# A change to a kernel

A Trainium2 kernel in raw Bass. Each change is traced through the code before it is run; then its result is given, and at the end why.

## The inputs

The reference program's inputs, by name, type and shape:

~~~text
x: float32 [16, 56, 256]
ctx_1024: float32 [16, 1500, 128]
mask_BxS2_bf1: bool [16, 1500]
L0_xattn_Wq: float32 [256, 2048]
L0_xattn_Wk: float32 [128, 1024]
L0_xattn_Wv: float32 [128, 1024]
L0_xattn_Wo: float32 [2048, 256]
L0_ffn_factors: float32 [8, 256, 256]
L0_ffn_bias: float32 [256]
L1_xattn_Wq: float32 [256, 2048]
L1_xattn_Wk: float32 [128, 2048]
L1_xattn_Wv: float32 [128, 2048]
L1_xattn_Wo: float32 [2048, 256]
L1_xattn_gq: float32 [128]
L1_xattn_gk: float32 [128]
L1_ffn_w_router: float32 [256, 16]
L1_ffn_we1: float32 [16, 256, 128]
L1_ffn_we3: float32 [16, 256, 128]
L1_ffn_we2: float32 [16, 128, 256]
L1_ffn_ws1: float32 [256, 512]
L1_ffn_ws3: float32 [256, 512]
L1_ffn_ws2: float32 [512, 256]
~~~

## The kernel

This version passes the check below. Parts that the changes do not touch are left out, as marked.

~~~python
import collections
import itertools
from collections import namedtuple
from contextlib import ExitStack
import concourse.bass as bass
from concourse import mybir
F32 = mybir.dt.float32
F32R = mybir.dt.float32r
BF16 = mybir.dt.bfloat16
U8 = mybir.dt.uint8
ALU = mybir.AluOpType
ACT = mybir.ActivationFunctionType
AX = mybir.AxisListType
B, QS, D = 16, 56, 256
S, C = 1500, 128
H, HD, G0 = 16, 128, 8
KT, NT = 125, 12
QW, HALF = H * QS, H * QS // 2
TT, NTT = 112, 8
KC = D // 128
# ... lines 21 to 36 left out
def plan():
    made = collections.Counter()
    def add(kind, b):
# ... lines 40 to 58 left out
ORDER = [("S", 0, 0), ("S", 0, 1), ("S", 1, 0), ("S", 1, 1), ("D", 0, 0), ("D", 0, 1), ("-", 0, 0)]
ORDER += [("S", t, half) for t in range(2, NT) for half in range(2)]
assert len(ORDER) % 3 == 0
def need(eng, sem, value):
    if isinstance(value, int) and value <= 0:
        return
    eng.wait_ge(sem, value)
def layer_norm_vector(dve, m, s):
# ... lines 67 to 72 left out
    dve.tensor_scalar(m.vareps[:, :], m.meanvar[:, :, 1], LN_EPS, None, ALU.add).then_inc(s.ln_var, 1)
    dve.wait_ge(s.ln_std, 1)
    dve.reciprocal(m.rstd[:, :], m.std[:, :]).then_inc(s.ln_rstd, 1)
    dve.wait_ge(s.ln_rstd, 1)
    for j in range(NTT):
        dve.tensor_scalar(m.xn[:, j, :], m.x[:, j, :], m.meanvar[:, j, 0:1], m.rstd[:, j:j + 1],
                          ALU.subtract, ALU.mult).then_inc(s.xn, 1)
def layer_norm_scalar(act, m, s):
    act.wait_ge(s.ln_var, 1)
    act.activation(m.std[:, :], m.vareps[:, :], ACT.Sqrt).then_inc(s.ln_std, 1)
# ... lines 83 to 93 left out
PRE_RING = [job for job in PRE if job[0] not in "MT"]
PRE_SIDE = [job for job in PRE if job[0] in "MT"]
NPRE = 5
def copied_by(job):
    kind, half, i = job
# ... lines 99 to 101 left out
def before_attention(nc, m, a, tag, sem):
    s = semaphores(sem, tag, LN_SEMAPHORES + ["ld_x", "ld_mask", "ld_const", "ld_ident", "ld_w0", "ld_wq0", "ld_wq1", "ld_wq2", "ld_wq3", "ld_w1", "ld_land", "ld_nat", "const", "ready",
                 "on_act", "on_dve", "f_hi", "g_hi", "x_hi", "mcount", "ctx_hi", "q_hi", "ctx_lo", "kept",
                 "side_pe", "side_dve"])
    with ExitStack() as ctx:
        sb = lambda n, sh, dt: ctx.enter_context(nc.sbuf_tensor(f"{tag}_{n}", sh, dt))
        bk = [ctx.enter_context(nc.psum_tensor(f"{tag}_bk{i}", [128, 512], F32)) for i in range(NPRE)]
# ... lines 109 to 114 left out
        xn = lambda j: xn_most[:, j, :] if j < 6 else xn_rest[:, j - 6, :]
# ... lines 116 to 119 left out
        vareps, std, rstd = sb("vareps", [TT, NTT], F32), sb("std", [TT, NTT], F32), sb("rstd", [TT, NTT], F32)
# ... lines 121 to 132 left out
        def _(sp):
# ... lines 134 to 142 left out
            sp.wait_ge(s.ready, 8)
# ... lines 144 to 151 left out
        def _(act):
            def root(half):
                four = slice(4 * half, 4 * half + 4)
                act.wait_ge(s.ln_var, half + 1)
                act.activation(std[:, four], vareps[:, four], ACT.Sqrt).then_inc(s.ln_std, 1)
            for job in PRE_RING:
# ... lines 158 to 163 left out
                if job == ("q", 0, 6):
                    act.wait_ge(s.ld_land, 16)
                    act.activation(m.chi0[:, :], m.land[:, :], ACT.Copy).then_inc(s.ctx_hi, 1)
                if job == ("q", 1, 0):
                    act.wait_ge(s.on_act, copied(("q", 0, 14)))
                    act.wait_ge(s.on_dve, copied(("q", 0, 15)))
                    act.activation(m.qhi0[:, :], q_first, ACT.Copy).then_inc(s.q_hi, 1)
                if job == ("q", 1, 5):
                    act.wait_ge(s.ld_nat, 16)
                    act.wait_ge(s.ready, PRE_RING.index(("turn", 1, 1)) + 1)
                    act.activation(m.xq[:, :, :].bitcast(F32R), nat[:, :, :], ACT.Copy).then_inc(s.kept, 1)
                if kind == "fold":
                    act.wait_ge(s.ready, n)
                    act.activation(pair(fold_hi, i), bank[:, :], ACT.Copy, scale=SCALE).then_inc(s.f_hi, 1)
                elif kind == "gram":
                    act.wait_ge(s.ready, n)
                    act.activation(m.norm_hi[:, 512 * i:512 * i + 512], bank[:, :], ACT.Copy).then_inc(s.g_hi, 1)
                elif kind == "turn":
                    act.wait_ge(s.ready, n)
                    act.activation(xhi[:, i, half_of(half)], bank[:, 0:HALF], ACT.Copy).then_inc(s.x_hi, 1)
                elif kind == "q" and copied_by(job) == "act":
                    act.wait_ge(s.ready, n)
                    act.activation(q_rows(half, i), bank[:, 0:HALF].rearrange("p (b q) -> p b q", q=QS), ACT.Copy).then_inc(s.on_act, 1)
        @block.gpsimd
        def _(pool):
            for i in range(NLOW):
                pool.wait_ge(s.ctx_hi, 1)
                cols = slice(S // NLOW * i, S // NLOW * (i + 1))
                pool.tensor_tensor(m.clo0[:, cols], m.land[:, cols], m.chi0[:, cols].bitcast(F32), ALU.subtract).then_inc(s.ctx_lo, 1)
            pool.wait_ge(s.q_hi, 1)
            pool.tensor_tensor(m.qlo0[:, :], q_first, m.qhi0[:, :].bitcast(F32), ALU.subtract).then_inc(s.kept, 1)
        @block.vector
        def _(dve):
            def norm_sums(half):
# ... lines 198 to 203 left out
                four = slice(4 * half, 4 * half + 4)
                dve.wait_ge(s.ln_aggr, 4 * half + 4)
                dve.tensor_scalar(vareps[:, four], meanvar[:, four, 1], LN_EPS, None, ALU.add).then_inc(s.ln_var, 1)
            def norm_rows(half):
                four = slice(4 * half, 4 * half + 4)
                dve.wait_ge(s.ln_std, half + 1)
                dve.reciprocal(rstd[:, four], std[:, four]).then_inc(s.ln_rstd, 1)
                dve.wait_ge(s.ln_rstd, half + 1)
                for j in range(4 * half, 4 * half + 4):
                    dve.tensor_scalar(xn(j), m.x[:, j, :], meanvar[:, j, 0:1], rstd[:, j:j + 1],
                                      ALU.subtract, ALU.mult).then_inc(s.xn, 1)
            def side_job(job):
# ... lines 216 to 218 left out
                if kind == "M":
                    t, cols = i // 2, half_of(i % 2)
                    bias = m.mask_bias[:, 0, t:t + 1]
                    if t == 0:
                        dve.wait_ge(s.const, 4)
                        dve.tensor_scalar(m.top[:, cols], bank[0:KT, 0:HALF], bias, None, ALU.add).then_inc(s.side_dve, 1)
                    else:
                        dve.wait_ge(s.side_dve, n - 1)
                        dve.scalar_tensor_tensor(m.top[:, cols], bank[0:KT, 0:HALF], bias, m.top[:, cols], ALU.add, ALU.max).then_inc(s.side_dve, 1)
# ... lines 228 to 240 left out
            for job in PRE:
# ... lines 242 to 257 left out
                if job == ("gram", 0, 1):
                    dve.wait_ge(s.ld_mask, 16)
                    dve.tensor_scalar(m.mask_bias[:, :, :], masku[:, :, :], MASKED, -MASKED, ALU.mult, ALU.add).then_inc(s.const, 1)
                    dve.tensor_copy(maskf[:, :, :], masku[:, :, :]).then_inc(s.mcount, 1)
                    dve.wait_ge(s.mcount, 1)
                    dve.tensor_reduce(msum[:, :], maskf[:, :, :], AX.X, ALU.add).then_inc(s.mcount, 1)
                if copied_by(job) != "dve":
                    continue
                dve.wait_ge(s.ready, n)
                if kind == "fold":
                    dve.wait_ge(s.f_hi, i + 1)
                    dve.scalar_tensor_tensor(pair(fold_lo, i), bank[:, :], SCALE, pair(fold_hi, i).bitcast(F32),
                                             ALU.mult, ALU.subtract).then_inc(s.on_dve, 1)
                elif kind == "gram":
                    dve.wait_ge(s.g_hi, i + 1)
                    cols = slice(512 * i, 512 * i + 512)
                    dve.tensor_tensor(m.norm_lo[:, cols], bank[:, :], m.norm_hi[:, cols].bitcast(F32),
                                      ALU.subtract).then_inc(s.on_dve, 1)
                elif kind == "valid":
                    dve.tensor_scalar(m.valid[:, :], bank[:, 0:B], 1.0, None, ALU.min).then_inc(s.on_dve, 1)
                elif kind == "turn":
                    dve.wait_ge(s.x_hi, 2 * half + i + 1)
                    dve.tensor_tensor(xlo[:, i, half_of(half)], bank[:, 0:HALF], xhi[:, i, half_of(half)].bitcast(F32),
                                      ALU.subtract).then_inc(s.on_dve, 1)
# ... lines 282 to 284 left out
        def _(pe):
# ... lines 286 to 302 left out
            for job in PRE:
# ... lines 304 to 309 left out
                if n >= NPRE:
                    old = PRE_RING[n - NPRE]
                    pe.wait_ge(s.on_act if copied_by(old) == "act" else s.on_dve, copied(old))
# ... lines 313 to 328 left out
                elif kind == "turn":
                    pe.wait_ge(s.ld_ident, 16)
                    pe.wait_ge(s.xn, 4 * half + 4)
# ... lines 332 to 342 left out
                last.then_inc(s.ready, 1)
# ... lines 344 to 350 left out
def first_attention(nc, m, a, tag, sem):
# ... lines 352 to 356 left out
    with ExitStack() as ctx:
        sb = lambda n, sh, dt: ctx.enter_context(nc.sbuf_tensor(f"{tag}_{n}", sh, dt))
# ... lines 359 to 380 left out
        def wait_bank(pe, b, kind, t, half):
            at = ORDER.index((kind, t, half)) - 3
            while True:
                if at < 0:
                    b, at = b - 1, at + len(ORDER)
# ... lines 386 to 417 left out
        def _(act):
            def query_high(b):
                need(act, s.scores, 2 * NT * (b - 1))
                act.activation(qhi[b % 2][:, :], m.qs[:, b, :, :].rearrange("p h q -> p (h q)"), ACT.Copy).then_inc(s.q_hi, 1)
            def context_high(b, part):
# ... lines 423 to 427 left out
                act.activation(chi[b % 2][:, cols], land[:, cols], ACT.Copy).then_inc(s.ctx_hi, 1)
            def nat_high(b):
                act.wait_ge((s.ld_nat0, s.ld_nat1)[b % 2], 16 * ((b + 1) // 2))
                act.wait_ge(s.side_dve, number(last_of(b - 1, "NA"), "MTNA"))
                act.activation(xq[:, :, :].bitcast(F32R), nat[b % 2][:, :, :], ACT.Copy).then_inc(s.nat_hi, 1)
# ... lines 433 to 441 left out
            def norms_out(b):
                act.wait_ge(s.sum_dve, NBLK * (b + 1))
                act.wait_ge(s.sum_act, NBLK_A * (b + 1))
                act.activation(m.rk[:, b, :, :], msq[:, :, :], ACT.Copy, bias=RMS_EPS, scale=1.0 / HD).then_inc(s.rk_pre, 1)
            def exp(b, t):
# ... lines 447 to 451 left out
                for i in range(2):
                    act.wait_ge(s.scores, 2 * (NT * b + t) + i + 1)
                    act.activation(P[t % NP][:, HALF * i:HALF * i + HALF], bank_of("S", t, i)[0:KT, 0:HALF], ACT.Exp,
                                   bias=m.mask_bias[:, b, t:t + 1]).then_inc(s.probs, 1)
            def values_out(b):
                act.wait_ge(s.pv, NT * b + NT)
                dst = m.qs[:, b, :, :].rearrange("p (a h) q -> p a (h q)", a=2)
                act.activation(dst, psO[:, :, 0:HALF], ACT.Copy, scale=m.valid[:, b:b + 1]).then_inc(s.o_raw, 1)
            def sums_out(b, half):
                act.wait_ge(s.den, 2 * b + half + 1)
                need(act, s.o_done, 2 * b)
                act.activation(den[:, half, :], bank_of("D", 0, half)[:, 0:HALF], ACT.Copy).then_inc(s.den_out, 1)
# ... lines 464 to 467 left out
            for b in range(B):
                for t in range(NT):
# ... lines 470 to 481 left out
                    for n in STEP_JOBS[b, t]:
                        if JOBS[n].kind == "A":
                            add_up(n)
                        if JOBS[n].kind == "V":
                            i = JOBS[n].i
                            act.wait_ge(s.side_pe, n + 1)
                            act.activation(m.vo[:, 2 * i:2 * i + 2, :], side[n % 3][:, :], ACT.Copy).then_inc(s.side_act, 1)
# ... lines 489 to 495 left out
        def _(pool):
            def context_low(b, i):
                pool.wait_ge(s.ctx_hi, 2 * b - 1 if i == 0 else 2 * b)
                cols = slice(S // NLOW * i, S // NLOW * (i + 1))
                pool.tensor_tensor(clo[b % 2][:, cols], land[:, cols], chi[b % 2][:, cols].bitcast(F32),
                                   ALU.subtract).then_inc(s.ctx_lo, 1)
            def query_low(b):
# ... lines 503 to 505 left out
                pool.tensor_tensor(qlo[b % 2][:, :], m.qs[:, b, :, :].rearrange("p h q -> p (h q)"),
                                   qhi[b % 2][:, :].bitcast(F32), ALU.subtract).then_inc(s.q_lo, 1)
            def add(b, t):
                pool.wait_ge(s.probs, 2 * (NT * b + t + 1))
                if t == 1:
                    need(pool, s.den, 2 * b)
                    pool.tensor_tensor(acc[:, :], P[0][:, :], P[1][:, :], ALU.add).then_inc(s.acc, 1)
                else:
                    pool.wait_ge(s.acc, (NT - 1) * b + t - 1)
                    pool.tensor_tensor(acc[:, :], acc[:, :], P[t % NP][:, :], ALU.add).then_inc(s.acc, 1)
            def halve(n):
                buf = prod[(number(n, "N") - 1) % NPROD]
                pool.wait_ge(s.side_dve, number(n, "MTNA"))
                pool.tensor_tensor(buf[:, :, 0:C // 2], buf[:, :, 0:C // 2], buf[:, :, C // 2:C], ALU.add).then_inc(s.half_sum, 1)
# ... lines 520 to 531 left out
            for b in range(B):
                for t in range(NT):
                    if t == 10 and b + 1 < B:
                        make_shift(b + 1)
                    if t > 0:
                        add(b, t)
# ... lines 538 to 550 left out
        def _(dve):
            def keep_max(n):
# ... lines 553 to 555 left out
                bias = m.mask_bias[:, b, t:t + 1]
                dve.wait_ge(s.side_pe, n + 1)
                if t == 0:
                    dve.tensor_scalar(top[:, cols], bank, bias, None, ALU.add).then_inc(s.side_dve, 1)
                else:
                    dve.wait_ge(s.side_dve, number(job_at("M", b, JOBS[n].i - 2), "MTNA"))
                    dve.scalar_tensor_tensor(top[:, cols], bank, bias, top[:, cols], ALU.add, ALU.max).then_inc(s.side_dve, 1)
# ... lines 563 to 568 left out
            def twice_less_high(b):
                need(dve, s.nat_hi, b)
                dve.scalar_tensor_tensor(xq[:, :, :].bitcast(F32), nat[b % 2][:, :, :], 2.0, xq[:, :, :].bitcast(F32),
                                         ALU.mult, ALU.subtract).then_inc(s.xq, 1)
            def multiply(n):
                kind, b, i = JOBS[n]
                at = number(n, kind) - 1
                if n == first_of(b, "N"):
                    dve.wait_ge(s.xq, b + 1)
                if kind == "N":
                    need(dve, s.sum_dve, at + 1 - NPROD)
                    to, (t, g) = prod[at % NPROD], BLOCKS_N[i]
                else:
                    need(dve, s.sum_act, at + 1 - NPROD_ACT)
                    to, (t, g) = prod_act[at % NPROD_ACT], BLOCKS_A[i]
# ... lines 584 to 586 left out
                dve.tensor_tensor(to[:, :, :], bank, xt.unsqueeze(1).to_broadcast([KT, 4, C]),
                                  ALU.mult).then_inc(s.side_dve, 1)
            def add_up(b, i):
                (t, g), at = BLOCKS_N[i], NBLK * b + i
                if i == 0:
                    need(dve, s.rk_pre, b)
                dve.wait_ge(s.half_sum, at + 1)
                dve.tensor_reduce(msq[:, t, 4 * g:4 * g + 4], prod[at % NPROD][:, :, 0:C // 2], AX.X, ALU.add).then_inc(s.sum_dve, 1)
            def invert(b, j):
                dve.wait_ge(s.den_out, 2 * b + j // 4 + 1)
                part = den[:, j // 4, TT * (j % 4):TT * (j % 4) + TT]
                dve.reciprocal(part, part).then_inc(s.inv, 1)
# ... lines 599 to 610 left out
            for b in range(B):
                for t in range(NT):
# ... lines 613 to 615 left out
                    for at, n in enumerate(jobs):
                        side_job(n)
                        if at == 3 and b > 0 and 2 <= t < 2 + QBLK:
                            invert(b - 1, t - 2)
                    if b == B - 1 and 2 <= t < 2 + QBLK and len(jobs) < 4:
                        invert(b - 1, t - 2)
# ... lines 622 to 624 left out
            for j in range(QBLK):
                invert(B - 1, j)
        @block.tensor
        def _(pe):
# ... lines 629 to 651 left out
            def sums(b, half):
                pe.wait_ge(s.acc, (NT - 1) * (b + 1))
                wait_bank(pe, b + 1, "D", 0, half)
                pe.matmul(bank_of("D", 0, half)[:, 0:HALF], m.ones[0:KT, :], acc[:, HALF * half:HALF * half + HALF],
                          start=True, stop=True).then_inc(s.den, 1)
            def side_job(n):
# ... lines 658 to 675 left out
                elif kind == "V":
                    pe.wait_ge(s.ld_wv, 16)
                    pe.wait_ge(s.ld_wo, 16)
                    for c in range(2):
                        last = pe.matmul(bank[:, D * c:D * c + D], m.wvT[:, i, :], m.vo[:, 2 * i + c, :], start=True, stop=True)
# ... lines 681 to 709 left out
def second_attention(nc, m, a, tag, sem):
# ... lines 711 to 714 left out
    with ExitStack() as ctx:
        sb = lambda n, sh, dt: ctx.enter_context(nc.sbuf_tensor(f"{tag}_{n}", sh, dt))
# ... lines 717 to 749 left out
        def _(act):
            def high_parts(b, par):
                need(act, s.ld_land, 16 * b)
                need(act, s.scores, NT * (b - 1))
                act.activation(chi[par][:, :], land[:, :], ACT.Copy).then_inc(s.ctx_hi, 1)
                act.activation(qhi[par][:, :], m.qs[:, bass.ds(b, 1), :, :].rearrange("p o h q -> p (o h q)"),
                               ACT.Copy).then_inc(s.q_hi, 1)
# ... lines 757 to 764 left out
            def values_out(b):
                act.wait_ge(s.pv, NT * b + NT)
                dst = m.qs[:, bass.ds(b, 1), :, :].rearrange("p o (a h) q -> p (o a) (h q)", a=2)
                act.activation(dst, psO[:, :, 0:HALF], ACT.Copy).then_inc(s.o_raw, 1)
# ... lines 769 to 777 left out
            def keep_fold(i):
                act.wait_ge(s.fold_pe, i + 1)
                act.activation(fold_rows(i), fold_bank(i), ACT.Copy).then_inc(s.fold_act, 1)
# ... lines 781 to 788 left out
            for i in range(KC):
                act.wait_ge(s.y_pe, i + 1)
                act.activation(land[:, HALF * i:HALF * i + HALF], slots[:, 0, i, 0:HALF], ACT.Copy).then_inc(s.y_act, 1)
        @block.gpsimd
        def _(pool):
            def low_parts(b, par):
                pool.wait_ge(s.ctx_hi, b + 1)
                pool.tensor_tensor(clo[par][:, :], land[:, :], chi[par][:, :].bitcast(F32), ALU.subtract).then_inc(s.ctx_lo, 1)
            def add(b, par, t):
                pool.wait_ge(s.probs, NT * b + t + 1)
                if t == 1:
                    need(pool, s.den, b)
                    pool.tensor_tensor(acc[:, :], P[0][:, :], P[1][:, :], ALU.add).then_inc(s.acc, 1)
                else:
                    pool.wait_ge(s.acc, (NT - 1) * b + t - 1)
                    pool.tensor_tensor(acc[:, :], acc[:, :], P[t % NP][:, :], ALU.add).then_inc(s.acc, 1)
            def body(b, par, nxt, nxt2):
                for t in range(NT):
                    if t > 0:
                        add(b, par, t)
# ... lines 809 to 813 left out
        def _(dve):
            def scale_scores(b, par, t):
# ... lines 816 to 818 left out
                rk = m.rk[:, bass.ds(b, 1), t, :].rearrange("p o (a h) -> p (o a) h", a=2).unsqueeze(3)
                dve.tensor_tensor(scaled[t % 2][:, :].rearrange("p (a h q) -> p a h q", a=2, q=QS), src,
                                  rk.to_broadcast([KT, 2, H // 2, QS]), ALU.mult).then_inc(s.scaled, 1)
            def query_low(b, par):
                dve.wait_ge(s.q_hi, b + 1)
                dve.tensor_tensor(qlo[par][:, :], m.qs[:, bass.ds(b, 1), :, :].rearrange("p o h q -> p (o h q)"),
                                  qhi[par][:, :].bitcast(F32), ALU.subtract).then_inc(s.q_lo, 1)
            def invert(b):
                dve.wait_ge(s.den, b + 1)
                need(dve, s.o_done, 2 * b)
                for half in range(2):
                    dve.reciprocal(inv[:, half, :], norm_banks[:, half, 0:HALF]).then_inc(s.inv, 1)
# ... lines 831 to 836 left out
            def body(b, par, nxt, nxt2):
                start = isinstance(b, int) and b == 0
                for t in range(NT):
                    for bt, tt in tile_ahead(LAG, b, t):
                        scale_scores(bt, bt % 2, tt)
                    if t == 0 and not start:
                        invert(b - 1)
# ... lines 844 to 858 left out
            invert(B - 1)
            normalise(B - 1)
        @block.tensor
        def _(pe):
# ... lines 863 to 909 left out
            def fold(i):
# ... lines 911 to 913 left out
                for c in range(2):
                    last = pe.matmul(fold_bank(i)[:, D * c:D * c + D], m.wvT1[:, 2 * i + c, :], m.vo[:, 2 * i + c, :], start=True, stop=True)
# ... lines 916 to 923 left out
                for half in range(2):
                    scores_half(0, 0, t, half)
            for i in range(5, 8):
                fold(i)
            batches(pe, body)
            pe.wait_ge(s.scaled, NT * B)
            pe.wait_ge(s.o_done, B)
            values_fold(0, range(0, 4))
            sums(B - 1)
            values_fold(0, range(4, H)).then_inc(s.y_pe, 1)
# ... lines 934 to 947 stand in the diff
    MID += [("r", 1, h)] if h < H else []
    MID += [("k", 1, h - 1)] if h >= 1 else []
RING = [job for job in MID if job[0] not in ("ms", "ya")]
NRING = 7
NWQ = 4
# ... lines 953 to 959 stand in the diff
def layer_norm_half_vector(dve, m, s, half):
    tiles = range(4 * half, 4 * half + 4)
    for j in tiles:
        dve.bn_stats(m.stats[:, j, :], m.x[:, j, :]).then_inc(s.ln_stats, 1)
    for j in tiles:
        dve.wait_ge(s.ln_stats, j + 1)
        dve.bn_aggr(m.meanvar[:, j, :], m.stats[:, j, :]).then_inc(s.ln_aggr, 1)
    four = slice(4 * half, 4 * half + 4)
    dve.wait_ge(s.ln_aggr, 4 * half + 4)
    dve.tensor_scalar(m.vareps[:, four], m.meanvar[:, four, 1], LN_EPS, None, ALU.add).then_inc(s.ln_var, 1)
    dve.wait_ge(s.ln_std, half + 1)
    dve.reciprocal(m.rstd[:, four], m.std[:, four]).then_inc(s.ln_rstd, 1)
    dve.wait_ge(s.ln_rstd, half + 1)
    for j in tiles:
        dve.tensor_scalar(m.xn[:, j, :], m.x[:, j, :], m.meanvar[:, j, 0:1], m.rstd[:, j:j + 1],
                          ALU.subtract, ALU.mult).then_inc(s.xn, 1)
def layer_norm_half_scalar(act, m, s, half):
    four = slice(4 * half, 4 * half + 4)
    act.wait_ge(s.ln_var, half + 1)
    act.activation(m.std[:, four], m.vareps[:, four], ACT.Sqrt).then_inc(s.ln_std, 1)
def between_layers(nc, m, a, tag, sem):
# ... lines 981 to 987 stand in the diff
        yT = m.xnT
        fac = sb("fac", [128, KC, RANK, D], F32)
        fsum = sb("fsum", [128, KC, D], F32)
        bias = sb("bias", [TT, D], F32)
        wq = fac[:, :, :, :].rearrange("p k r d -> p k (r d)")
        wqh = [sb(f"wqh{i}", [128, KC, HD], F32R) for i in range(NWQ)]
        wql = [sb(f"wql{i}", [128, KC, HD], F32R) for i in range(NWQ)]
        xhi, xlo = sb("xhi", [128, KC, QW], F32R), sb("xlo", [128, KC, QW], F32R)
        wkT = sb("wkT", [HD, H, C], F32)
        gains = sb("gains", [HD, 2], F32)
        gain = sb("gain", [HD, 1], F32)
# ... lines 999 to 1006 stand in the diff
        qn = [sb(f"qn{i}", [HD, HALF], F32) for i in range(2)]
        block = ctx.enter_context(nc.Block())
        bank_of = lambda job: bk[RING.index(job) % NRING]
        qs_of = lambda half, h: m.qs[:, 8 * half:8 * half + 8, h, :]
        wide = lambda bank: bank[:, 0:HALF].rearrange("p (b q) -> p b q", q=QS)
        @block.sync
        def _(sp):
            sp.dma_start(fac[:, :, :, :], a.factors).then_inc(s.ld_fac, 16)
            sp.dma_start(bias[:, :], a.bias.to_broadcast([TT, D])).then_inc(s.ld_bias, 16)
# ... lines 1016 to 1018 left out
            sp.dma_start(wq[:, :, :], a.wq1).then_inc(s.ld_wq, 16)
# ... lines 1020 to 1022 left out
            sp.wait_ge(s.ready, RING.index(("y", 1, 1)) + 1)
            sp.dma_start(m.vo[:, :, :], a.wo1).then_inc(s.ld_next, 16)
            sp.wait_ge(s.ld_next, 64)
        @block.gpsimd
        def _(pool):
            for i in range(2):
                pool.memset(rhi[i][:, :].bitcast(F32), 0.0).then_inc(s.zero, 1)
                pool.memset(rlo[i][:, :].bitcast(F32), 0.0).then_inc(s.zero, 1)
            pool.wait_ge(s.ld_bias, 16)
            def weights_low(n):
                need(pool, s.ready, RING.index(("q", (n - NWQ) // H, (n - NWQ) % H)) + 1 if n >= NWQ else 0)
                pool.wait_ge(s.w_hi, n + 1)
# ... lines 1035 to 1056 stand in the diff
                act.wait_ge(s.ms, H * half + H)
                act.activation(std[half][:, :], bk[7][0:H, 0:HALF], ACT.Sqrt, bias=m.eps[0:H, 0:1], scale=1.0 / HD).then_inc(s.std, 1)
            def round_inverse(half):
                act.wait_ge(s.rinv, 4 * half + 4)
                act.wait_ge(s.zero, 4)
                act.activation(rhi[half][0:H, :], std[half][:, :], ACT.Copy).then_inc(s.r_hi, 1)
            def weights_high(n):
                act.wait_ge(s.ld_wq, 16)
                need(act, s.ready, RING.index(("q", (n - NWQ) // H, (n - NWQ) % H)) + 1 if n >= NWQ else 0)
                act.activation(wqh[n % NWQ][:, :, :], wq[:, :, HD * (n % H):HD * (n % H) + HD], ACT.Copy).then_inc(s.w_hi, 1)
            act.activation(m.rk[:, :, :, :], m.rk[:, :, :, :], ACT.Sqrt).then_inc(s.rk_std, 1)
            act.activation(ident_r[:, :], m.ident[:, :], ACT.Copy).then_inc(s.one_r, 1)
            act.activation(one_r[:, :], m.row_of[:, 128 - H:255], ACT.Copy).then_inc(s.one_r, 1)
            for job in MID:
                kind, half, i = job
                cols = slice(HALF * half, HALF * half + HALF)
                if job == ("t1", 0, 0) or job == ("q", 0, 3):
                    layer_norm_half_scalar(act, m, s1, half if kind == "t1" else 1)
                if job == ("y", 1, 1) or job == ("q", 0, 8):
                    layer_norm_half_scalar(act, m, s2, 0 if kind == "y" else 1)
                if job == ("y", 1, 0):
                    for n in range(NWQ - 1):
                        weights_high(n)
                if job == ("q", 1, 2):
                    round_inverse(0)
                if job == ("k", 0, 13):
                    round_inverse(1)
                if kind == "ms" and i == H - 1:
                    root(half)
                if taken_by(job) != "act" and kind not in ("t2", "q"):
                    continue
                bank = bank_of(job)
                act.wait_ge(s.ready, RING.index(job) + 1)
                if kind == "y":
                    act.activation(yT[:, i, cols], bank[:, 0:HALF], ACT.Copy).then_inc(s.on_act, 1)
                elif kind == "t1":
                    act.activation(m.xnT[:, i, cols], bank[:, 0:HALF], ACT.Copy).then_inc(s.on_act, 1)
                elif kind == "t2":
                    act.activation(xhi[:, i, cols], bank[:, 0:HALF], ACT.Copy).then_inc(s.x_hi, 1)
# ... lines 1096 to 1107 stand in the diff
                    act.activation(qs_of(half, i), wide(bank), ACT.Copy).then_inc(s.on_act, 1)
        @block.vector
        def _(dve):
            def invert(half, part):
                dve.wait_ge(s.std, half + 1)
                piece = std[half][:, TT * part:TT * part + TT]
                dve.reciprocal(piece, piece).then_inc(s.rinv, 1)
            def inverse_low(half):
# ... lines 1116 to 1121 stand in the diff
            dve.tensor_scalar(gain[:, :], gains[:, 0:1], gains[:, 1:2], SCALE, ALU.mult, ALU.mult).then_inc(s.gain, 1)
# ... lines 1123 to 1130 stand in the diff
                    for part in range(4):
                        invert(0, part)
                    inverse_low(0)
                    dve.wait_ge(s.gain, 1)
                if kind == "r" and half == 0 and 10 <= i < 14:
                    invert(1, i - 10)
                if job == ("r", 0, 15):
                    inverse_low(1)
                bank = bank_of(job)
                dve.wait_ge(s.ready, RING.index(job) + 1)
                if kind == "o":
                    two = m.x[:, 4 * half + 2 * i:4 * half + 2 * i + 2, :]
                    dve.tensor_tensor(two, bank[0:TT, :].rearrange("p (j d) -> p j d", d=D), two, ALU.add).then_inc(s.on_dve, 1)
                    if i == 1:
# ... lines 1145 to 1151 stand in the diff
                    if i == 1:
                        dve.wait_ge(s.on_dve, taken(job))
                        dve.wait_ge(s1.xn, 4 * half + 4)
                        layer_norm_half_vector(dve, m, s2, half)
                elif kind == "t2":
                    dve.wait_ge(s.x_hi, 2 * half + i + 1)
# ... lines 1158 to 1164 stand in the diff
                    if half == 1 and i < 2:
                        dve.wait_ge(s.ready, RING.index(("k", 0, H - 2 + i)) + 1)
                    dve.wait_ge(s.on_act if taken_by(("q", half, i)) == "act" else s.on_dve, taken(("q", half, i)))
                    dve.scalar_tensor_tensor(qn[i % 2][:, :].rearrange("p (b q) -> p b q", q=QS), wide(bank), gain[:, 0:1],
                                             qs_of(half, i), ALU.mult, ALU.mult).then_inc(s.on_dve, 1)
        @block.tensor
        def _(pe):
            for job in MID:
                kind, half, i = job
                cols = slice(HALF * half, HALF * half + HALF)
                if kind == "ms":
                    pe.wait_ge(s.sq_lo, H * half + i + 1)
                    pe.wait_ge(s.one_r, 2)
# ... lines 1178 to 1185 stand in the diff
                if n >= NRING and job != ("y", 1, 1):
# ... lines 1187 to 1193 stand in the diff
                        last = pe.matmul(bank[:, 0:HALF], m.vo[:, h, 128 * i:128 * i + 128], qs_of(half, h), start=h == 0, stop=h == H - 1)
                    if kind == "ya":
                        continue
                elif kind == "o":
                    pe.wait_ge(s.on_act, taken(("y", half, 1)))
                    for c in range(4):
                        j = 4 * half + 2 * i + c // 2
                        last = pe.transpose(bank[0:TT, 128 * c:128 * c + 128], yT[:, c % 2, TT * j:TT * j + TT], m.ident[:, :])
                elif kind in ("t1", "t2"):
                    pe.wait_ge((s1 if kind == "t1" else s2).xn, 4 * half + 4)
                    for c in range(4):
                        j = 4 * half + c
                        last = pe.transpose(bank[:, TT * c:TT * c + TT], m.xn[:, j, 128 * i:128 * i + 128], m.ident[0:TT, 0:TT])
                elif kind == "f":
                    pe.wait_ge(s.on_act, taken(("t1", half, 1)))
                    pe.wait_ge(s.fac, 1)
                    for c in range(2):
                        j = 4 * half + 2 * i + c
                        for kc in range(KC):
                            last = pe.matmul(bank[0:TT, D * c:D * c + D], m.xnT[:, kc, TT * j:TT * j + TT], fsum[:, kc, :],
                                             start=kc == 0, stop=kc == KC - 1)
# ... lines 1215 to 1221 stand in the diff
                        last = pe.matmul(bank[:, 0:HALF], wqh[n % NWQ][:, kc, :], xhi[:, kc, cols], start=False, stop=kc == KC - 1)
                elif kind == "r":
                    pe.wait_ge(s.r_lo, half + 1)
                    pe.wait_ge(s.one_r, 2)
                    one = ident_r[:, i:i + 1].to_broadcast([128, 128])
                    pe.matmul(bank[:, 0:HALF], one, rlo[half][:, :], start=True, stop=False)
                    last = pe.matmul(bank[:, 0:HALF], one, rhi[half][:, :], start=False, stop=True)
                else:
                    pe.wait_ge(s.on_dve, taken(("r", half, i)))
                    pe.wait_ge(s.ld_wk, 16)
                    last = pe.matmul(bank[:, 0:HALF], wkT[:, i, :], qn[i % 2][:, :], start=True, stop=True)
                last.then_inc(s.ready, 1)
# ... lines 1234 to 1243 left out
    return next(g for g, (units, half) in enumerate(GROUPS) if u in units)
# ... lines 1245 to 1248 left out
def after_attention(nc, m, a, out, tag, sem):
    s = semaphores(sem, tag, LN_SEMAPHORES + ["ld_r", "ld_e", "pad", "o_pe", "o_dve", "y_pe", "y_act", "t_pe", "t_act", "x_hi", "x_lo",
                 "route", "logit", "exp", "best", "rt", "w_hi", "w_lo", "h1", "h3", "silu", "hid", "h_hi", "h_lo", "y", "add", "st_out"])
    with ExitStack() as ctx:
        sb = lambda n, sh, dt: ctx.enter_context(nc.sbuf_tensor(f"{tag}_{n}", sh, dt))
        bk = [ctx.enter_context(nc.psum_tensor(f"{tag}_bk{i}", [128, 512], F32)) for i in range(8)]
# ... lines 1255 to 1265 left out
        we = [sb(f"we{i}", [128, 2 * KC * 128 + D], F32) for i in range(NWE)]
# ... lines 1267 to 1269 left out
        whi = [sb(f"whi{i}", [128, 2 * KC * 128 + D], F32R) for i in range(NW)]
        wlo = [sb(f"wlo{i}", [128, 2 * KC * 128 + D], F32R) for i in range(NW)]
# ... lines 1272 to 1275 left out
        bank_o = lambda i: bk[(4, 5, 6, 7)[i]]
        bank_y = lambda i: bk[(6, 7)[i]]
        bank_t = lambda i: bk[(4, 5, 6, 7)[i]]
        bank_route = bk[6]
        bank_h1 = lambda u: bk[u % 2]
        bank_h3 = lambda u: bk[2 + u % 2]
        def bank_out(half, j):
            return bk[4 + 2 * half + j // 2][0:TT, D * (j % 2):D * (j % 2) + D]
        @block.sync
        def _(sp):
            sp.dma_start(wr[:, :, :], a.w_router).then_inc(s.ld_r, 16)
            for e in range(NEXP):
                if e >= NWE:
                    sp.wait_ge(s.w_lo, e - NWE + 1)
# ... lines 1290 to 1293 left out
            for half in range(2):
                for i in range(2):
                    sp.wait_ge(s.add, 4 * (len(GROUPS) - 2 + half) + 2 * i + 2)
# ... lines 1297 to 1300 left out
        def _(act):
            def weights_high(e):
# ... lines 1303 to 1305 left out
                act.activation(whi[e % NW][:, :], we[e % NWE][:, :], ACT.Copy).then_inc(s.w_hi, 1)
            def tokens_high(half):
                for kc in range(KC):
                    n = 2 * half + kc
                    act.wait_ge(s.t_pe, n + 1)
                    act.activation(m.xnT[:, kc, half_of(half)], bank_t(n)[:, 0:HALF], ACT.Copy).then_inc(s.t_act, 1)
                act.wait_ge(s.t_act, 2 * half + 2)
                act.activation(xhi[:, :, half_of(half)], m.xnT[:, :, half_of(half)], ACT.Copy).then_inc(s.x_hi, 1)
            def values_out(i):
                act.wait_ge(s.y_pe, i + 1)
                act.activation(yT[1][:, i, :], bank_y(i)[:, 0:HALF], ACT.Copy).then_inc(s.y_act, 1)
# ... lines 1317 to 1320 left out
            def hidden_high(u):
# ... lines 1322 to 1324 left out
                act.activation(hhi[u % NPART][:, :], hid[u % NHID][:, :], ACT.Copy).then_inc(s.h_hi, 1)
# ... lines 1326 to 1353 left out
        def _(pool):
            def weights_low(e):
                if e >= NW:
                    pool.wait_ge(s.y, 2 * last_group_of(e - NW) + 2)
                pool.wait_ge(s.w_hi, e + 1)
                pool.tensor_tensor(wlo[e % NW][:, :], we[e % NWE][:, :], whi[e % NW][:, :].bitcast(F32), ALU.subtract).then_inc(s.w_lo, 1)
            def tokens_low(half):
                pool.wait_ge(s.x_hi, half + 1)
                pool.tensor_tensor(xlo[:, :, half_of(half)], m.xnT[:, :, half_of(half)], xhi[:, :, half_of(half)].bitcast(F32),
                                   ALU.subtract).then_inc(s.x_lo, 1)
            weights_low(0)
            weights_low(1)
            tokens_low(0)
            weights_low(2)
            weights_low(3)
            tokens_low(1)
            for e in range(SHARED, NEXP):
                weights_low(e)
        @block.vector
        def _(dve):
            def rows_in(half):
                for i in range(2 * half, 2 * half + 2):
                    dve.wait_ge(s.o_pe, i + 1)
                    two = m.x[:, 2 * i:2 * i + 2, :]
                    dve.tensor_tensor(two, bank_o(i)[0:TT, :].rearrange("p (j d) -> p j d", d=D), two, ALU.add).then_inc(s.o_dve, 1)
# ... lines 1379 to 1384 left out
            def hidden_low(u):
# ... lines 1386 to 1388 left out
                dve.tensor_tensor(hlo[u % NPART][:, :], hid[u % NHID][:, :], hhi[u % NPART][:, :].bitcast(F32),
                                  ALU.subtract).then_inc(s.h_lo, 1)
            def add_rows(g, i):
                units, half = GROUPS[g]
                e = UNITS[units[0]][0]
                need(dve, s.add, added_before(g))
                dve.wait_ge(s.y, 2 * g + i + 1)
                for j in range(2 * i, 2 * i + 2):
                    weight = 1.0 / (TOPK + 1.0) if e < SHARED else cw[:, 4 * half + j, e - SHARED:e - SHARED + 1]
                    row = m.x[:, 4 * half + j, :]
                    dve.scalar_tensor_tensor(row, bank_out(half, j), weight, row, ALU.mult, ALU.add).then_inc(s.add, 1)
            def norm_sums(half):
# ... lines 1401 to 1406 left out
                four = slice(4 * half, 4 * half + 4)
                dve.wait_ge(s.ln_aggr, 4 * half + 4)
                dve.tensor_scalar(m.vareps[:, four], m.meanvar[:, four, 1], LN_EPS, None, ALU.add).then_inc(s.ln_var, 1)
            def norm_rows(half):
                four = slice(4 * half, 4 * half + 4)
                dve.wait_ge(s.ln_std, half + 1)
                dve.reciprocal(m.rstd[:, four], m.std[:, four]).then_inc(s.ln_rstd, 1)
                dve.wait_ge(s.ln_rstd, half + 1)
                for j in range(4 * half, 4 * half + 4):
                    dve.tensor_scalar(m.xn[:, j, :], m.x[:, j, :], m.meanvar[:, j, 0:1], m.rstd[:, j:j + 1],
                                      ALU.subtract, ALU.mult).then_inc(s.xn, 1)
            def logits():
# ... lines 1419 to 1422 left out
                dve.tensor_tensor(lsub[:, :, :], lg, lmax[:, :].unsqueeze(2).to_broadcast([TT, NTT, E]),
                                  ALU.subtract).then_inc(s.logit, 1)
# ... lines 1425 to 1434 left out
            def weights():
                dve.wait_ge(s.rt, NTT)
                dve.tensor_tensor(sel[:, :, :], ex[:, :, 0:E], rest[:, :, 0:E], ALU.subtract).then_inc(s.rt, 1)
                dve.wait_ge(s.rt, NTT + 1)
                dve.tensor_reduce(top[:, :], sel[:, :, :], AX.X, ALU.add).then_inc(s.rt, 1)
# ... lines 1440 to 1442 left out
                dve.scalar_tensor_tensor(cw[:, :, :], sel[:, :, :], TOPK / (TOPK + 1.0),
                                         rtop[:, :].unsqueeze(2).to_broadcast([TT, NTT, E]), ALU.mult, ALU.mult).then_inc(s.rt, 1)
# ... lines 1445 to 1481 left out
        def _(pe):
            def gates(u):
                e, half = UNITS[u]
                pe.wait_ge(s.w_lo, e + 1)
# ... lines 1486 to 1495 left out
            def rows_out(g):
# ... lines 1497 to 1500 left out
                need(pe, s.add, added_before(g))
                for j in range(4):
                    tokens = slice(TT * j, TT * j + TT)
                    y = bank_out(half, j)
                    for u in units:
# ... lines 1506 to 1508 left out
                        hi, lo = whi[e % NW][:, 512:512 + D], wlo[e % NW][:, 512:512 + D]
# ... lines 1510 to 1514 left out
            for kind, i in SEQ:
# ... lines 1516 to 1519 left out
                elif kind == "o":
# ... lines 1521 to 1523 left out
                    for c in range(4):
                        at = TT * (2 * (i % 2) + c // 2)
                        last = pe.transpose(bank_o(i)[0:TT, 128 * c:128 * c + 128], yT[half][:, c % 2, at:at + TT], m.ident[:, :])
# ... lines 1527 to 1532 left out
                elif kind == "t":
                    half, kc = i // 2, i % 2
                    pe.wait_ge(s.xn, 4 * half + 4)
# ... lines 1536 to 1539 left out
                    for c in range(4):
                        last = pe.transpose(bank_t(i)[:, TT * c:TT * c + TT], m.xn[:, 4 * half + c, 128 * kc:128 * kc + 128],
# ... lines 1542 to 1551 left out
def build(nc, a, out):
    with ExitStack() as ctx:
        sb = lambda n, sh, dt: ctx.enter_context(nc.sbuf_tensor(n, sh, dt))
# ... lines 1555 to 1562 left out
        m.x = sb("x", [TT, NTT, D], F32)
        def with_norm_buffers(run, *args):
            with ExitStack() as inner:
                add = lambda n, sh: inner.enter_context(nc.sbuf_tensor(f"{args[0]}_{n}", sh, F32))
                m.xn, m.xnT = add("xn", [TT, NTT, D]), add("xnT", [128, KC, QW])
                m.stats, m.meanvar = add("stats", [TT, NTT, 6]), add("meanvar", [TT, NTT, 2])
                m.vareps, m.std, m.rstd = add("vareps", [TT, NTT]), add("std", [TT, NTT]), add("rstd", [TT, NTT])
                run(*args[1:])
        kept = ExitStack()
        m.spare = kept.enter_context(nc.sbuf_tensor("spare", [128, H * D], F32))
        m.land = kept.enter_context(nc.sbuf_tensor("land", [C, S], F32))
        m.vo = m.spare[:, :].rearrange("p (h d) -> p h d", d=D)
# ... lines 1575 to 1589 left out
        with ExitStack() as early:
            m.wvT1 = early.enter_context(nc.sbuf_tensor("wvT1", [HD, H, C], F32))
# ... lines 1592 to 1636 left out
~~~

## The check

Each version is built for the chip and then run in the instruction-level simulator with its race detector on. The run must end, and the outputs must be finite and agree with the reference within bounds. A version can fail by a data race, a semaphore race, a deadlock, NaN or inf, wrong values, a read of memory that it has not written, or a refusal by the build. The simulator fills memory that was never written with NaN and refuses most reads of bytes that still belong to an earlier tile. The race detector takes semaphore waits and drains, with what follows from them, as order. Queue order serves between TensorE's matmuls and transposes, except in the row-tile case below; on another engine it does not order a compute instruction's write after an earlier compute instruction's read, whatever the distance. It also counts as data races, when nothing orders them, two engines on one PSUM bank and 32-partition quadrant, reads included; two matmuls from different row tiles of one tiling mode into one bank and quadrant; and two Pool instructions in which different Q7 cores both read or both write the same 16 partitions, the cores being counted from each operand's start partition. A wait on an engine's compute instruction covers its earlier compute instructions. Most reads of SBUF or PSUM bytes last written under another tensor's name are refused, padding included.

## Change 1, to the kernel above

~~~diff
--- before.py
+++ after.py
@@ -934,14 +934,15 @@
             values_fold(1, range(H)).then_inc(s.y_pe, 1)
 MID = [("y", 0, 0), ("y", 0, 1), ("y", 1, 0), ("o", 0, 0), ("o", 0, 1), ("ya", 1, 1)]
 MID += [("t1", 0, 0), ("t1", 0, 1), ("f", 0, 0), ("f", 0, 1), ("y", 1, 1), ("t2", 0, 0), ("t2", 0, 1), ("o", 1, 0), ("o", 1, 1)]
-for h in range(H + 1):
-    MID += [("q", 0, h)] if h < H else []
-    MID += [("ms", 0, h - 1)] if h >= 1 else []
+for h in range(H):
+    MID += [("q", 0, h)]
+    MID += [("ms", 0, h - 2)] if h >= 2 else []
     MID += [("t1", 1, 0), ("t1", 1, 1), ("f", 1, 0), ("f", 1, 1)] if h == 5 else []
     MID += [("t2", 1, 0), ("t2", 1, 1)] if h == 10 else []
 for h in range(H + 10):
     MID += [("q", 1, h)] if h < H else []
-    MID += [("ms", 1, h - 1)] if 1 <= h <= H else []
+    MID += [("ms", 0, H - 2 + h)] if h < 2 else []
+    MID += [("ms", 1, h - 2)] if 2 <= h < H + 2 else []
     MID += [("r", 0, h - 9)] if 9 <= h < H + 9 else []
     MID += [("k", 0, h - 10)] if h >= 10 else []
 for h in range(H + 1):
@@ -953,7 +954,7 @@
 def taken_by(job):
     kind, half, i = job
     if kind == "q":
-        return "dve" if half == 0 and i % 2 else "act"
+        return "dve" if half == 0 else "act"
     return {"y": "act", "t1": "act", "k": "act", "o": "dve", "f": "dve", "r": "dve", "t2": "dve"}.get(kind)
 def taken(job):
     return sum(taken_by(j) == taken_by(job) for j in RING[:RING.index(job) + 1])
@@ -981,7 +982,7 @@
     s1 = semaphores(sem, tag + "1", LN_SEMAPHORES)
     s2 = semaphores(sem, tag + "2", LN_SEMAPHORES)
     s = semaphores(sem, tag, ["ld_fac", "ld_bias", "ld_wq", "ld_wk", "ld_g", "ld_next", "ready", "on_act", "on_dve", "fac", "gain",
-                 "zero", "one_r", "bias", "rk_std", "rk_inv", "x_hi", "w_hi", "w_lo", "sq", "sq_hi", "sq_lo", "ms", "std", "rinv", "r_hi", "r_lo"])
+                 "zero", "one_r", "bias", "rk_std", "rk_inv", "x_hi", "w_hi", "w_lo", "w_lo1", "sq", "sq_hi", "sq_lo", "ms", "std", "rinv", "r_hi", "r_lo"])
     with ExitStack() as ctx:
         sb = lambda n, sh, dt: ctx.enter_context(nc.sbuf_tensor(f"{tag}_{n}", sh, dt))
         bk = [ctx.enter_context(nc.psum_tensor(f"{tag}_bk{i}", [128, 512], F32)) for i in range(8)]
@@ -999,8 +1000,8 @@
         ident_r = sb("ident_r", [128, 128], F32R)
         one_r = sb("one_r", [128, 128 + H - 1], F32R)
         sq = [sb(f"sq{i}", [HD, HALF], F32) for i in range(2)]
-        sqh = [sb(f"sqh{i}", [HD, HALF], F32R) for i in range(2)]
-        sql = [sb(f"sql{i}", [HD, HALF], F32R) for i in range(2)]
+        sqh = [sb(f"sqh{i}", [HD, HALF], F32R) for i in range(3)]
+        sql = [sb(f"sql{i}", [HD, HALF], F32R) for i in range(3)]
         std = [sb(f"std{i}", [H, HALF], F32) for i in range(2)]
         rhi = [sb(f"rhi{i}", [128, HALF], F32R) for i in range(2)]
         rlo = [sb(f"rlo{i}", [128, HALF], F32R) for i in range(2)]
@@ -1035,22 +1036,23 @@
                 pool.tensor_tensor(wql[n % NWQ][:, :, :], wq[:, :, HD * (n % H):HD * (n % H) + HD], wqh[n % NWQ][:, :, :].bitcast(F32),
                                    ALU.subtract).then_inc(s.w_lo, 1)
             def square_low(n):
-                need(pool, s.ms, n - 1)
+                need(pool, s.ms, n - 2)
+                pool.wait_ge(s.sq, n + 1)
                 pool.wait_ge(s.sq_hi, n + 1)
-                pool.tensor_tensor(sql[n % 2][:, :], sq[n % 2][:, :], sqh[n % 2][:, :].bitcast(F32), ALU.subtract).then_inc(s.sq_lo, 1)
-            def add_bias(half):
-                pool.wait_ge(s1.xn, 4 * half + 4)
-                four = m.x[:, 4 * half:4 * half + 4, :]
-                pool.tensor_tensor(four, four, bias[:, :].unsqueeze(1).to_broadcast([TT, 4, D]), ALU.add).then_inc(s.bias, 1)
-            add_bias(0)
-            for n in range(NWQ - 1):
+                pool.tensor_tensor(sql[n % 3][:, :], sq[n % 2][:, :], sqh[n % 3][:, :].bitcast(F32), ALU.subtract).then_inc(s.sq_lo, 1)
+            def add_bias(j):
+                pool.wait_ge(s1.xn, j // 4 * 4 + 4)
+                pool.tensor_tensor(m.x[:, j, :], m.x[:, j, :], bias[:, :], ALU.add).then_inc(s.bias, 1)
+            for j in range(4):
+                add_bias(j)
+            for n in range(0, NWQ - 1, 2):
                 weights_low(n)
             for n in range(2 * H):
-                if n == 3:
-                    add_bias(1)
                 square_low(n)
-                if n + NWQ - 1 < 2 * H:
+                if n % 2 == 1 and n + NWQ - 1 < 2 * H:
                     weights_low(n + NWQ - 1)
+                if n < 4:
+                    add_bias(4 + n)
         @block.scalar
         def _(act):
             def root(half):
@@ -1096,12 +1098,11 @@
                 elif kind == "q":
                     n = H * half + i
                     need(act, s.sq_lo, n - 1)
-                    act.activation(sq[i % 2][:, :], bank[:, 0:HALF], ACT.Square).then_inc(s.sq, 1)
+                    act.activation(sq[n % 2][:, :], bank[:, 0:HALF], ACT.Square).then_inc(s.sq, 1)
+                    need(act, s.ms, n - 2)
+                    act.activation(sqh[n % 3][:, :], bank[:, 0:HALF], ACT.Square).then_inc(s.sq_hi, 1)
                     if taken_by(job) == "act":
                         act.activation(qs_of(half, i), wide(bank), ACT.Copy).then_inc(s.on_act, 1)
-                    act.wait_ge(s.sq, n + 1)
-                    need(act, s.ms, n - 1)
-                    act.activation(sqh[i % 2][:, :], sq[i % 2][:, :], ACT.Copy).then_inc(s.sq_hi, 1)
                     if n + NWQ - 1 < 2 * H:
                         weights_high(n + NWQ - 1)
                 else:
@@ -1116,6 +1117,11 @@
                 dve.wait_ge(s.r_hi, half + 1)
                 dve.wait_ge(s.zero, 4)
                 dve.tensor_tensor(rlo[half][0:H, :], std[half][:, :], rhi[half][0:H, :].bitcast(F32), ALU.subtract).then_inc(s.r_lo, 1)
+            def weights_low(n):
+                need(dve, s.ready, RING.index(("q", (n - NWQ) // H, (n - NWQ) % H)) + 1 if n >= NWQ else 0)
+                dve.wait_ge(s.w_hi, n + 1)
+                dve.tensor_tensor(wql[n % NWQ][:, :, :], wq[:, :, HD * (n % H):HD * (n % H) + HD], wqh[n % NWQ][:, :, :].bitcast(F32),
+                                  ALU.subtract).then_inc(s.w_lo1, 1)
             dve.wait_ge(s.ld_fac, 16)
             dve.tensor_reduce(fsum[:, :, :], fac[:, :, :, :].rearrange("p k r d -> p k d r"), AX.X, ALU.add).then_inc(s.fac, 1)
             dve.wait_ge(s.ld_g, 16)
@@ -1123,8 +1129,12 @@
             dve.wait_ge(s.rk_std, 1)
             for i in range(B):
                 dve.reciprocal(m.rk[:, i, :, :], m.rk[:, i, :, :]).then_inc(s.rk_inv, 1)
+            for n in range(1, NWQ - 1, 2):
+                weights_low(n)
             for job in RING:
                 kind, half, i = job
+                if kind == "q" and i % 2 == 0 and H * half + i + NWQ - 1 < 2 * H:
+                    weights_low(H * half + i + NWQ - 1)
                 if taken_by(job) != "dve":
                     continue
                 if job == ("r", 0, 0):
@@ -1145,7 +1155,7 @@
                         dve.wait_ge(s.on_dve, taken(job))
                         layer_norm_half_vector(dve, m, s1, half)
                 elif kind == "f":
-                    dve.wait_ge(s.bias, half + 1)
+                    dve.wait_ge(s.bias, 4 * half + 4)
                     two = m.x[:, 4 * half + 2 * i:4 * half + 2 * i + 2, :]
                     dve.scalar_tensor_tensor(two, bank[0:TT, :].rearrange("p (j d) -> p j d", d=D), float(RANK) ** -0.5, two,
                                              ALU.mult, ALU.add).then_inc(s.on_dve, 1)
@@ -1158,7 +1168,7 @@
                     dve.tensor_tensor(xlo[:, i, HALF * half:HALF * half + HALF], bank[:, 0:HALF],
                                       xhi[:, i, HALF * half:HALF * half + HALF].bitcast(F32), ALU.subtract).then_inc(s.on_dve, 1)
                 elif kind == "q":
-                    dve.wait_ge(s.sq, H * half + i + 1)
+                    dve.wait_ge(s.sq_hi, H * half + i + 1)
                     dve.tensor_copy(qs_of(half, i), wide(bank)).then_inc(s.on_dve, 1)
                 else:
                     need(dve, s.ready, RING.index(("k", half, i - 2)) + 1 if i >= 2 else 0)
@@ -1178,8 +1188,9 @@
                     if half == 1 and i == 0:
                         pe.wait_ge(s.std, 1)
                     one = one_r[:, H - 1 - i:H - 1 - i + 128]
-                    pe.matmul(bk[7][:, 0:HALF], one, sql[i % 2][:, :], start=i == 0, stop=False)
-                    pe.matmul(bk[7][:, 0:HALF], one, sqh[i % 2][:, :], start=False, stop=i == H - 1).then_inc(s.ms, 1)
+                    at = (H * half + i) % 3
+                    pe.matmul(bk[7][:, 0:HALF], one, sql[at][:, :], start=i == 0, stop=False)
+                    pe.matmul(bk[7][:, 0:HALF], one, sqh[at][:, :], start=False, stop=i == H - 1).then_inc(s.ms, 1)
                     continue
                 n = RING.index(("y", half, i) if kind == "ya" else job)
                 bank = bk[n % NRING]
@@ -1187,7 +1198,7 @@
                     old = RING[n - NRING]
                     pe.wait_ge(s.on_act if taken_by(old) == "act" else s.on_dve, taken(old))
                     if old[0] == "q":
-                        pe.wait_ge(s.sq, H * old[1] + old[2] + 1)
+                        pe.wait_ge(s.sq_hi, H * old[1] + old[2] + 1)
                 if kind in ("y", "ya"):
                     heads = {"ya": range(0, H // 2), "y": range(H // 2 if (half, i) == (1, 1) else 0, H)}[kind]
                     for h in heads:
@@ -1215,7 +1226,7 @@
                 elif kind == "q":
                     pe.wait_ge(s.on_dve, taken(("t2", half, 1)))
                     n = H * half + i
-                    pe.wait_ge(s.w_lo, n + 1)
+                    pe.wait_ge((s.w_lo, s.w_lo1)[n % 2], n // 2 + 1)
                     for kc in range(KC):
                         pe.matmul(bank[:, 0:HALF], wql[n % NWQ][:, kc, :], xhi[:, kc, cols], start=kc == 0, stop=False)
                         pe.matmul(bank[:, 0:HALF], wqh[n % NWQ][:, kc, :], xlo[:, kc, cols], start=False, stop=False)
~~~

### Trace

1. The diff, hunk by hunk.
   - `MID`: `ms` jobs trail their `q` by two; `ms(0,14)` and `ms(0,15)` move after `q(1,0)` and `q(1,1)`.
   - `taken_by`: every half-0 `q` is copied by DVE.
   - Semaphore `w_lo1` added.
   - `sqh`, `sql`: three buffers instead of two.
   - Pool: `square_low` uses slot `n % 3` and `ms` lag `n - 2`; `add_bias` goes per row tile; `weights_low` for even n only.
   - ACT: `sqh` is squared straight from the bank, before the copy.
   - DVE: new `weights_low` for odd n, one before the loop, the others at `q` jobs with even i.
   - Bias wait becomes `4 * half + 4`; DVE's q copy and PE's bank reuse wait on `sq_hi`; PE `ms` uses slot `at`; PE q waits on one of the two low semaphores.

2. Slots of the squares. `H` = 16, so `i % 2` and `n % 2` agree. Could ACT overwrite `sqh[n % 3]` while it is read? At n = 3 slot 0 was used by n = 0; `need(act, s.ms, 1)` means `ms(0,0)` has completed, and that matmul waited `sq_lo >= 1`, so Pool's read is also finished. `sql` has the same `need(pool, s.ms, n - 2)`. `sq[n % 2]` is guarded by `need(act, s.sq_lo, n - 1)`: at n = 2, `sq_lo >= 1`. At n = 31 the waits are `ms >= 29` and `sq_lo >= 30`, the same pattern. This closes.

3. PSUM banks of q. ACT now reads the bank twice, and DVE reads it for half 0. Could ACT and DVE collide there? DVE waits `dve.wait_ge(s.sq_hi, H * half + i + 1)`, and `sq_hi` is on the second Square, so both ACT reads are finished; in half 0 ACT reads no more. The Trainium skill's PSUM page makes such a same-bank overlap an error, reads included, and this wait prevents it. PE's reuse waits for both the copy and `sq_hi`. No conflict.

4. Counts of the split low weights. Pool does 0, 2, then n + 3 for odd n from 1 to 27: 4 to 30, sixteen in all. DVE does 1, then 3 to 17 in half 0 (eight) and 19 to 31 in half 1 (seven), sixteen in all. PE's `n // 2 + 1` gives 16 for n = 30 and for n = 31. Each semaphore has one incrementing engine. The counts agree.

5. Bias. Pool's eight adds give `bias` 4 after half 0 and 8 after half 1, matching DVE's `4 * half + 4`. Could `add_bias(4)`, placed at n = 0 and waiting `s1.xn >= 8`, block a cycle? DVE's half-1 norm sits at `o(1,1)` and waits for the ACT Sqrt at `q(0,3)`. ACT reaches that after `q(0,2)`, which needs `sq_lo >= 1`, from `square_low(0)`, issued before `add_bias(4)`. PE's `q(0,0)` to `q(0,2)` need low weights 0, 1, 2, all made ahead of the loops. DVE's upfront `weights_low(1)` waits `w_hi >= 2`, which ACT supplies at `y(1,0)` after only the first two y jobs. No cycle here.

6. DVE's new waits in half 0. At `q(0,0)` it does `weights_low(3)`, waiting `w_hi >= 4`. ACT issues `weights_high(0..2)` first and then `weights_high(n + 3)` at the end of q number n, so `w_hi` is n + 4 after q number n. DVE at `q(0,0)` thus waits for ACT to finish `q(0,0)`, which does not wait on anything DVE has yet to do: PE's bank for `q(0,0)` (RING index 14) was `f(0,0)` at index 7, already taken by DVE. The pattern holds at `q(0,8)`: DVE has passed `f(1,1)` and given `s2.ln_var`, so ACT's Sqrt there runs. Half 0 proceeds.

7. DVE's new waits in half 1. Before the change DVE met `continue` at every `q(1,i)` and went straight to `r(0,0)`. Now each even i stops first at `weights_low(16 + i + 3)`.
   - `q(1,0)`: `weights_low(19)` waits `w_hi >= 20`; ACT gives 20 at the end of q number 16. It passes.
   - `q(1,2)`: `weights_low(21)` runs `dve.wait_ge(s.w_hi, n + 1)`, that is 22. After q number 17, `w_hi` is 21. The 22nd increment is `weights_high(21)`, issued at the end of ACT's own `q(1,2)` branch.

8. Does ACT reach that point? At the top of `q(1,2)`, ahead of the q branch, ACT has `if job == ("q", 1, 2): round_inverse(0)`, and `round_inverse(0)` starts with `act.wait_ge(s.rinv, 4 * half + 4)`, that is `rinv >= 4`. The only increments of `rinv` are in DVE's `invert`. Its first four calls, `for part in range(4): invert(0, part)`, stand under `if job == ("r", 0, 0):`, and the next calls, `invert(1, ...)`, come at `r(0,10)`. In `MID`, `r(0, h - 9)` first appears at h = 9, after `q(1,9)`. DVE's program therefore must pass `q(1,2)`, `q(1,4)`, `q(1,6)` and `q(1,8)` before it inverts.

9. The cycle: DVE at `q(1,2)` waits for `w_hi` 22 from ACT, with `rinv` at 0; ACT at `q(1,2)` waits for `rinv` 4 from DVE, with `w_hi` at 21. Each increment lies behind the other's wait in its own program. Could another engine supply either? Pool and PE increment neither semaphore. Could the left-out lines hold an early invert? The DVE loop is printed from `for job in RING` through `r(0,0)`, with no other call. Pool may run on a little and PE fills what banks it can, but neither releases the pair. The Trainium skill's page on hangs describes this as an unsatisfiable set of semaphore waits.

10. Remaining places. `root(0)` follows `ms(0,15)`, after `q(1,1)` and before `round_inverse(0)`, so `std` itself is available. The buffers grow by two tiles of 448 × 4 bytes, 3584 bytes per partition; the total cannot be formed. The new DVE subtract has legal SBUF operands, the same as Pool's old one. `m.qs` half 0 written by DVE is after PE's y reads, through `ready` and `sq_hi`.

11. Weighing: no race or illegal operand emerges earlier. The cycle of steps 7 to 9 does not depend on timing, so the forecast is a deadlock in `between_layers` at `q(1,2)`.

Verdict before the run: it deadlocks (chance of passing: 3 in 100).

### Result

The version deadlocked.

~~~text
DeadlockException: Deadlock detected!
simulate(): machine quiescent with 6 timeline(s) still parked — deadlock:
  Core 0: ACT waits for DVE, DVE waits for ACT.
  Core 0: ACT is stuck at I-16730 (EventSemaphore, just before kernel.py:1064): mid_rinv (Sem197) is 0 and must be >= 4. DVE I-17152 (Reciprocal, kernel.py:1115) would add 1, but comes 7 instructions after I-17141, where DVE is stuck; 7 more instructions would add to it.
  Core 0: DVE is stuck at I-17141 (TensorTensor, kernel.py:1123): mid_w_hi (Sem189) is 21 and must be >= 22. ACT I-16740 (Activation, kernel.py:1068) would add 1, but comes 7 instructions after I-16730, where ACT is stuck; 10 more instructions would add to it.
  Core 0: PL is stuck at I-16475 (EventSemaphore, just before kernel.py:1042): mid_sq (Sem192) is 18 and must be >= 19. ACT I-16734 (Activation, kernel.py:1101) would add 1, but comes 3 instructions after I-16730, where ACT is stuck; 13 more instructions would add to it.
  Core 0: SP is stuck at I-18218 (EventSemaphore, just before kernel.py:738): barrier_Pool_Activation_PE_DVE_SP_release (Sem97) is 0 and must be >= 1. PL I-18221 (EventSemaphore, just before kernel.py:796) would add 4, but comes 41 instructions after I-16475, where PL is stuck; 2 more instructions would add to it.
  Core 0: PE is stuck at I-17746 (EventSemaphore, just before kernel.py:1192): mid_sq_lo (Sem194) is 18 and must be >= 19. PL I-16476 (TensorTensor, kernel.py:1042) would add 1, but comes 1 instruction after I-16475, where PL is stuck; 13 more instructions would add to it.
~~~

## Trying a fix

Steps 7 to 9 found this: the message has DVE at `mid_w_hi` 21 of 22 and ACT at `mid_rinv` 0 of 4. The repair must issue `invert(0, part)` before `weights_low(21)`; moving it up keeps the split of the low weights.

~~~diff
--- before.py
+++ after.py
@@ -1134,4 +1134,7 @@
             for job in RING:
                 kind, half, i = job
+                if job == ("q", 1, 2):
+                    for part in range(4):
+                        invert(0, part)
                 if kind == "q" and i % 2 == 0 and H * half + i + NWQ - 1 < 2 * H:
                     weights_low(H * half + i + NWQ - 1)
@@ -1139,6 +1142,4 @@
                     continue
                 if job == ("r", 0, 0):
-                    for part in range(4):
-                        invert(0, part)
                     inverse_low(0)
                     dve.wait_ge(s.gain, 1)
~~~

`std` 1 comes from `root(0)` at `ms(0,15)`, which ACT passes before `q(1,2)`; DVE then gives `rinv` 4, ACT goes on to `w_hi` 22. `inverse_low(0)` still follows `r_hi`. The second group of inversions starts at `r(0,10)`, after the last new weight wait at `q(1,12)`, but ACT waits for it only in `round_inverse(1)` at `k(0,13)`, after its last `weights_high`, so it closes no like cycle. The new wait for `std` needs only earlier jobs. A race or a wrong value hidden behind the deadlock remains the main risk; no buffer is added. Chance of passing: 88 in 100.

The patched version passed the check.

The run confirms that the four inversions at `q(1,2)` end the cycle in the simulator; the patched version was not run on a chip. The patch cures the fault. `weights_low(21)` had to follow `std` 1 and the four reciprocals in any case, since ACT's `round_inverse(0)` stands before its `weights_high(21)`; the patch puts DVE's program in that order. "must issue `invert(0, part)` before `weights_low(21)`" is false: by the printed order, `round_inverse(0)` moved to `q(1,10)` also breaks the cycle (not run).

## Why change 1 failed

The deciding rule, from code and message, is that each increment sits behind the other engine's wait.

Before the change `round_inverse(0)` stood at the same job, but Pool made every low part and DVE skipped each `q(1,i)`, so it reached `r(0,0)` and inverted.

A chip would hang likewise (not run); the Trainium skill lists unsatisfiable waits as a hang cause.

The trace in hindsight. Steps 7 to 9 decided it, and they hold. Two statements on the way are inexact. Step 7's "each even i" holds only up to i = 12: at `q(1,14)` the sum 16 + 14 + 3 is 33, which fails `< 2 * H`. In step 6 DVE has not passed `f(1,1)` when ACT takes the Sqrt at `q(0,8)`: it gives `s2.ln_var` inside `f(1,1)` and waits there for that Sqrt.

The failing run reached `q(1,2)`, so the half-0 waits argued in steps 5 and 6 do progress. It tested the slot, bank and bias arguments of steps 2, 3 and 5 only as far as `sq_lo` 18; the patched version keeps those lines and ran to the end. The space total in step 10 rested on left-out lines; the build accepted it.

To carry over. When work that waits on a second engine is added to an engine's queue ahead of that engine's own signals, write both programs in order and check whether the second engine needs one of those later signals before it can supply the awaited count.
